# Early attention steps: middle score group sent through the unclipped-exponential path with a second buffer, and most V row copies moved from VectorE to ScalarE

A Trainium2 kernel in raw Bass, reviewed for correctness before it was run.

## The reference

~~~python
import numpy as np
import jax
import jax.numpy as jnp
def _softmax(x, axis=-1):
    return jax.nn.softmax(x, axis=axis)
def _gelu(x):
    return jax.nn.gelu(x, approximate=True)
def _silu(x):
    return jax.nn.silu(x)
def _sigmoid(x):
    return jax.nn.sigmoid(x)
def _layernorm(x, axis=-1, eps=1e-05):
    m = jnp.mean(x, axis=axis, keepdims=True)
    v = jnp.var(x, axis=axis, keepdims=True)
    return (x - m) / jnp.sqrt(v + eps)
def _scatter_add(tgt, idx, src, axis=0):
    return tgt.at[idx].add(src)
def _segment_sum(src, seg, n):
    return jax.ops.segment_sum(src, seg, n)
kernel_name = 'mk_macaron_d1_jaxref_r8_beb9ea'
def setup_inputs(seed: int=0):
    np.random.seed(seed)
    _w = jnp.asarray
    def _L0_attn_setup():
        import jax, jax.numpy as jnp
        import numpy as np
        D_MODEL = 128
        N_HEAD = 16
        HEAD_DIM = D_MODEL // N_HEAD
        EPS = 1e-06
        B, T = (4, 128)
        def _eml(x, agg, eps=EPS):
            return jnp.log(jnp.abs(x) + eps) - jnp.log(agg + eps)
        def _split_heads(t):
            b, s, _ = t.shape
            return t.reshape(b, s, N_HEAD, HEAD_DIM).transpose(0, 2, 1, 3)
        key = jax.random.key(seed)
        k0, k1, k2, k3 = jax.random.split(key, 4)
        x = jax.random.normal(k0, (B, T, D_MODEL), dtype=jnp.float32)
        bound = 0.1 / np.sqrt(D_MODEL)
        w_qkv = jax.random.uniform(k1, (3 * D_MODEL, D_MODEL), jnp.float32, -bound, bound)
        w_ky = jax.random.uniform(k2, (D_MODEL, D_MODEL), jnp.float32, -bound, bound)
        w_proj = jax.random.uniform(k3, (D_MODEL, D_MODEL), jnp.float32, -bound, bound)
        return {'x': x, 'w_qkv': w_qkv, 'w_ky': w_ky, 'w_proj': w_proj}
    _L0_attn_in = _L0_attn_setup()
    def _L0_ffn_setup():
        import jax, jax.numpy as jnp
        import numpy as np
        S, N, D, F, E = (256, 8, 128, 512, 8)
        STD = 0.02
        key = jax.random.key(seed)
        ks = jax.random.split(key, 5)
        x = jax.random.normal(ks[0], (S, N, D), dtype=jnp.float32)
        Wg = jax.random.normal(ks[1], (E, D), dtype=jnp.float32) * STD
        W1 = jax.random.normal(ks[2], (E, F, D), dtype=jnp.float32) * STD
        b1 = jnp.zeros((E, F), dtype=jnp.float32)
        W2 = jax.random.normal(ks[3], (E, D, F), dtype=jnp.float32) * STD
        b2 = jnp.zeros((E, D), dtype=jnp.float32)
        return {'x': x, 'Wg': Wg, 'W1': W1, 'b1': b1, 'W2': W2, 'b2': b2}
    _L0_ffn_in = _L0_ffn_setup()
    _d = {'L0_attn_x': _L0_attn_in['x'], 'L0_attn_w_qkv': _L0_attn_in['w_qkv'], 'L0_attn_w_ky': _L0_attn_in['w_ky'], 'L0_attn_w_proj': _L0_attn_in['w_proj'], 'L0_ffn_Wg': _L0_ffn_in['Wg'], 'L0_ffn_W1': _L0_ffn_in['W1'], 'L0_ffn_b1': _L0_ffn_in['b1'], 'L0_ffn_W2': _L0_ffn_in['W2'], 'L0_ffn_b2': _L0_ffn_in['b2']}
    _x0 = _d['L0_attn_x']
    _d['L0_attn_x'] = jax.random.normal(jax.random.fold_in(jax.random.key(seed), 1), (4, 512, 128), dtype=_x0.dtype)
    del _x0
    return _d
def reference(L0_attn_x, L0_attn_w_qkv, L0_attn_w_ky, L0_attn_w_proj, L0_ffn_Wg, L0_ffn_W1, L0_ffn_b1, L0_ffn_W2, L0_ffn_b2):
    def _L0_attn_ref(x, w_qkv, w_ky, w_proj):
        import jax, jax.numpy as jnp
        import numpy as np
        D_MODEL = 128
        N_HEAD = 16
        HEAD_DIM = D_MODEL // N_HEAD
        EPS = 1e-06
        B, T = (4, 128)
        def _eml(x, agg, eps=EPS):
            return jnp.log(jnp.abs(x) + eps) - jnp.log(agg + eps)
        def _split_heads(t):
            b, s, _ = t.shape
            return t.reshape(b, s, N_HEAD, HEAD_DIM).transpose(0, 2, 1, 3)
        b, t, _ = x.shape
        qkv = x @ w_qkv.T
        q, k, v = jnp.split(qkv, 3, axis=-1)
        q, k, v = (_split_heads(q), _split_heads(k), _split_heads(v))
        scale = 1.0 / np.sqrt(HEAD_DIM)
        L = jnp.einsum('bhqd,bhkd->bhqk', q, k) * scale
        mask = jnp.tril(jnp.ones((t, t), dtype=L.dtype))[None, None]
        k_y = _split_heads(x @ w_ky.T)
        L_y = jnp.einsum('bhqd,bhkd->bhqk', q, k_y) * scale
        agg = jnp.sum(jnp.exp(jnp.clip(L_y, -15.0, 15.0)) * mask, axis=-1, keepdims=True) + EPS
        r = _eml(L, agg)
        w = jax.nn.softplus(r) * mask
        A = w / (jnp.sum(w, axis=-1, keepdims=True) + EPS)
        out = jnp.einsum('bhqk,bhkd->bhqd', A, v)
        out = out.transpose(0, 2, 1, 3).reshape(b, t, D_MODEL)
        return out @ w_proj.T
    def _L0_ffn_ref(x, Wg, W1, b1, W2, b2):
        import jax, jax.numpy as jnp
        import numpy as np
        S, N, D, F, E = (256, 8, 128, 512, 8)
        STD = 0.02
        scores = jnp.einsum('snd,ed->sne', x, Wg)
        prob = jax.nn.softmax(scores, axis=-1)
        top1_idx = jnp.argmax(prob, axis=-1)
        top1_prob = jnp.take_along_axis(prob, top1_idx[..., None], axis=-1)[..., 0]
        y = jnp.zeros_like(x)
        n_experts = Wg.shape[0]
        for e in range(n_experts):
            h = jax.nn.gelu(jnp.einsum('snd,fd->snf', x, W1[e]) + b1[e], approximate=False)
            ye = jnp.einsum('snf,df->snd', h, W2[e]) + b2[e]
            mask = (top1_idx == e)[..., None]
            y = y + jnp.where(mask, ye * top1_prob[..., None], 0.0)
        return y
    x = L0_attn_x
    x = x + 0.5 * _L0_ffn_ref(_layernorm(x, axis=-1), L0_ffn_Wg, L0_ffn_W1, L0_ffn_b1, L0_ffn_W2, L0_ffn_b2)
    x = x + _L0_attn_ref(_layernorm(x, axis=-1), L0_attn_w_qkv, L0_attn_w_ky, L0_attn_w_proj)
    x = x + 0.5 * _L0_ffn_ref(_layernorm(x, axis=-1), L0_ffn_Wg, L0_ffn_W1, L0_ffn_b1, L0_ffn_W2, L0_ffn_b2)
    return x
_drawn_inputs = setup_inputs
def setup_inputs(seed=0):
    import zlib
    import numpy as np
    out = dict(_drawn_inputs(seed))
    spreads = {'L0_ffn_b1': (0.0, 0.8), 'L0_ffn_b2': (0.0, 0.457)}
    factors = {'L0_attn_w_qkv': 8.0,
     'L0_attn_w_ky': 8.0,
     'L0_attn_w_proj': 8.0,
     'L0_ffn_Wg': 2.965,
     'L0_ffn_W1': 5.925,
     'L0_ffn_W2': 5.367}
    for name, (base, spread) in spreads.items():
        noise = np.random.default_rng([zlib.crc32(name.encode()), seed]).standard_normal(out[name].shape)
        drawn = base * np.exp(spread * noise) if base else spread * noise
        out[name] = jnp.asarray(drawn.astype(out[name].dtype))
    for name, factor in factors.items():
        out[name] = (out[name] * factor).astype(out[name].dtype)
    return out
~~~

## The kernel before

This version passed the check below.

Parts that the change does not touch are left out, as marked.

~~~python
import numpy as np
import concourse.bass as bass
from concourse import mybir
from contextlib import ExitStack
P = 128
NT = 16
NB, TB = 4, 4
SEQ = TB * P
E, F = 8, 512
FC = F // P
W1_W = F + FC
RING = 4
FETCHED, FASTER = 4, 7
NS = NT + E - 1
H, HD = 16, 8
HP = H // 2
TERMS = 3
Q_TERMS = (0, 0, 1, 1, 0, 2, 1, 2)
K_TERMS = (0, 1, 0, 1, 2, 0, 2, 1)
PRODUCTS = len(Q_TERMS)
KROWS = HD * PRODUCTS
SQRT, EXP_AND_LN, GELU = 3, 6, 10
EPS = 1e-6
LN_EPS = 1e-5
SCALE = float(1.0 / np.sqrt(HD))
CLIP = 15.0 / SCALE
MASKED = -3.0e4
EXP_MOST, EXP_LEAST = float(np.exp(15.0)), float(np.exp(-15.0))
STEPS = NB * HP
LAG = HP + 4
SEG_J = ((0,), (3, 1), (2,))
SEG_N = (512, 512, 256)
SEG_MASK = (128, 0, 128)
Y_TILES = (((3, 0),), ((2, 0), (0, 384)), ((1, 0),))
Y_N = (512, 512, 256)
Y_MASK = (0, 128, 256)
Y_EXPS = (2, 6, 8)
DIRECT = (1, 2)
QUERY_PARTS = 4
QUAD = 32
PJ_BANK = 4
SLOTS = (slice(0, 2), slice(2, 4), slice(4, 6))
TWO_SLOTS = LAG
AV_BANK = 6
QV_BANK = 6
WEIGH_TILES = (0, 1, 3, 2)
AO_COL = 256
J_OFF = {0: 0, 3: 512, 1: 640, 2: 1024}
HEAD_W = 1280
STACK_DMAS = 16 * PRODUCTS
A_AT = HP - 1
R_AT = A_AT + 1
Q_AT = R_AT + 1
C_AT = LAG + HP - 1
V_AT = C_AT + 1
N_AT = LAG + HP + 1
T_AT = N_AT + 1
P_AT = T_AT + 1
X_AT = P_AT + 1
END_STEP = (NB - 1) * HP + X_AT + 2
LN_PARTS = ((0, 0, 2), (0, 2, 4), (1, 0, 1), (1, 1, 4), (2, 0, 3), (2, 3, 4))
PROJECTIONS = ((0, 0), (1, 0), (2, 0), (0, 1), (1, 1), (2, 1), (0, 2), (0, 3), (1, 2), (1, 3), (2, 2), (2, 3))
STACKS = ((0, 1), (1, 2), (2, 3), (3, 4), (4, 5), (5, 6), (6, 8), (8, 10), (10, 12))
FIRST_PROJECTIONS = 3
FIRST_ROWS = 2
LN_EARLY = (NB - 1) * HP + N_AT
TURN_AT = ((NB - 1) * HP + Q_AT + 8, (NB - 1) * HP + Q_AT + 9, STEPS + LAG - 1, (NB - 1) * HP + X_AT)
MIDDLE = (1, 2)
ROUTE_TILES = ((0, 8), (8, 16)), ((0, 8), (8, 16))
SCORE_BANKS, RANK_BANKS, INDEX_BANK, COEF_BANK = ((2, 3), (3, 2)), ((4, 5), (5, 4)), 2, 3
ROW_PARTS = ((0, 6), (6, 12), (12, 16))
TURN_BANK = ((0, 1, 0, 1), (0, 1, 0, 7), (7, 7, 0, 1))
def part_no(r, i):
    return r * len(ROUTE_TILES[0]) + i + 1
def leaving(v):
    return v - 3 if v % 2 == 1 and 0 <= v - 3 < STEPS else None
def fills_before(s):
    return 3 * min(s, STEPS) + 3 * max(0, min(s - LAG, STEPS))
def a_fill(s, g):
    return fills_before(s) + (2 * g + 1 if s >= LAG else g)
def b_fill(v, g):
    return fills_before(v + LAG) + (2 * g if v + LAG < STEPS else g)
FILLS = [(kind, s - (LAG if kind else 0), g) for s in range(STEPS + LAG) for g in range(3)
         for kind in (1, 0) if 0 <= s - (LAG if kind else 0) < STEPS]
def direct(s, g):
    return s >= LAG and g in DIRECT
def by_act(v, g):
    return v + LAG < STEPS and g == 2
def dve_reads(n):
    return sum(not (by_act if kind else direct)(s, g) for kind, s, g in FILLS[:n + 1])
def exps_before(s):
    return 8 * min(s, LAG) + 2 * max(s - LAG, 0)
def directs_before(s):
    return len(DIRECT) * max(s - LAG, 0)
def slot(n):
    return n % 2 if n < 3 * TWO_SLOTS else (n + 2) % 3
def ao_fill(v):
    return b_fill(v, 2) if v < STEPS else fills_before(v + LAG)
def ao_shared(v):
    return v + 3 + LAG >= STEPS
def ao_bank(v):
    return 2 * slot(ao_fill(v + 3)) if ao_shared(v) else AV_BANK
HEADS_IN = {ao_fill(v + 3): v + 2 for v in range(0, STEPS, 2) if ao_shared(v)}
def build(nc, x_in, wattn_in, wg_in, w1_in, w2_in, b2_in, out):
    f32, bf16, u32, i32 = mybir.dt.float32, mybir.dt.bfloat16, mybir.dt.uint32, mybir.dt.int32
    ALU, ACT, AX = mybir.AluOpType, mybir.ActivationFunctionType, mybir.AxisListType.X
    ds = bass.ds
    ctx = ExitStack()
    with ctx:
        def sb(name, shape, dt=f32):
            return ctx.enter_context(nc.sbuf_tensor(name, shape, dt))
        def sem(name):
            return ctx.enter_context(nc.semaphore(name))
        X = sb("X", [P, NT, P])
        R1 = sb("R1", [P, 8192])
        W1 = R1[:, 0:RING * W1_W].rearrange("p (r n) -> p r n", r=RING)
        W2 = R1[:, RING * W1_W:RING * W1_W + E * F]
        XN2 = R1[:, 0:2048].rearrange("p (n d) -> p n d", n=NT)
        XNT2 = R1[:, 2048:4096]
        REM = R1[:, 4096:5120].rearrange("p (r n) -> p r n", r=2)
        WB = R1[:, 0:5120].rearrange("p (r n) -> p r n", r=2)
        QP3 = R1[:, 5120:5888].bitcast(bf16).rearrange("p (t n) -> p t n", t=TERMS)
        AOT = R1[:, 5888:6400]
        AO = R1[:, 6400:6976].rearrange("p (i h c) -> p i h c", i=TB, h=H)
        NUM = R1[:, 6976:7488].rearrange("p (i h c) -> p i h c", i=TB, h=H)
        OT = R1[:, 7488:8000]
        QREM = OT
        stats = R1[:, 8000:8096].rearrange("p (n s) -> p n s", n=NT)
        mv = R1[:, 8096:8128].rearrange("p (n s) -> p n s", n=NT)
        lnt = R1[:, 8128:8192].rearrange("p (k n) -> p k n", k=4)
        R2 = sb("R2", [P, 4608])
        R2W = R2[:, :].rearrange("p (r n) -> p r n", r=3)[:, 0:3:2, 0:HEAD_W]
        VS = R2[:, HEAD_W:1536].rearrange("p (k h c) -> p k h c", k=2, h=H)
# ... lines 134 to 136 left out
        QS, YS, KS = stacks[:, 0], stacks[:, 1], stacks[:, 2]
        XSF = R3[:, 0:NT * 2 * P]
        XS = XSF.rearrange("p (t d) -> p t d", t=NT)
        XT = R3[:, 18048:18048 + NT * P]
        TC = R3[:, 20992:20992 + NT * TERMS * NS // 2].bitcast(bf16)\
# ... lines 142 to 144 left out
        RH = R3[:, 22528:23552].bitcast(bf16).rearrange("p (n r) -> p n r", n=NT)
        TH = R3[:, 23552:23552 + NT * NT // 2].bitcast(bf16).rearrange("p (n t) -> p n t", n=NT)
        TI = R3[:, 23680:23680 + NT * NT].bitcast(bf16).rearrange("p (n k t) -> p n k t", n=NT, k=2)
        SH = R3[:, 23936:23936 + NT * NS // 2].bitcast(bf16).rearrange("p (n s) -> p n s", n=NT)
        HT = R3[:, 8960:9984].rearrange("p (r n) -> p r n", r=2)
# ... lines 150 to 166 left out
        QT = sb("QT", [P, NT, P])
        VF = sb("V", [P, NT * H * (HD + 1) + QUAD])
        V = VF[:, 0:NT * H * (HD + 1)].rearrange("p (n h c) -> p n h c", n=NT, h=H)
        QPS = sb("QPS", [P, 2, HP, SEQ], bf16)
        QB = QPS[:, 0, :, :].rearrange("p q n -> p (q n)")[:, 0:TERMS * 2 * SEQ]\
            .rearrange("p (t n) -> p t n", t=TERMS)
        LATE = R1[:, 5888:7424].bitcast(bf16).rearrange("p (t n) -> p t n", t=TERMS)
        SP3 = (LATE, R2B[:, 0], R2B[:, 2], QB, LATE, R2B[:, 0])
        CL3 = sb("CL3", [P, 2, SEQ])
        CL = [CL3] + [R2[:, 1536 + a:1536 + a + 2 * n].rearrange("p (r n) -> p r n", r=2)
                      for a, n in ((0, 4 * P), (8 * P, 2 * P))]
        WA = sb("WA", [P, 5, P])
        WH = sb("WH", [P, 2, P])
        WG = sb("WG", [P, E])
        WC = sb("WC", [P, E])
        shift = sb("shift", [P, NT])
        ident = sb("ident", [P, P])
        tri = sb("tri", [P, P])
        ones = sb("ones", [P, P])
        MA = sb("MA", [P, SEQ + P])
        MB = sb("MB", [P, 5 * P], i32)
# ... lines 188 to 204 left out
        PS = ctx.enter_context(nc.psum_tensor("PS", [P, 8, 512], f32))
        rows_d = nc.dram_tensor("rows_d", (NT * P, 2 * P), f32, kind="Internal").ap()
        x_d = nc.dram_tensor("x_d", (NT * P, P), f32, kind="Internal").ap()
# ... lines 208 to 262 left out
        s_qc = sem("q_copied")
        s_vc = sem("v_copied")
        s_pa = sem("ly_ready")
        s_e = sem("exp_summed")
        s_qsc = sem("q_scaled")
        s_qt = sem("scaled_q_transposed")
# ... lines 269 to 278 left out
        s_clip = sem("exps_clipped_and_masked")
        s_asum = sem("clipped_exps_summed")
        s_ln = sem("ln_done")
        s_av = sem("av_done")
# ... lines 283 to 299 left out
        s_ot = sem("attn_out_transposed")
        s_otc = sem("attn_out_t_copied")
        s_pr = sem("attn_projected")
        s_out = sem("output_stored")
        aggf = agg[:, :, :, :].rearrange("p i par s -> p (i par s)")
        WCOL = (0, 2, 3)
        def weights(v):
            return (WB[:, 0].rearrange("p (r n) -> p r n", r=2), WB[:, 1].rearrange("p (r n) -> p r n", r=2),
                    R2W)[v % 3]
        def stack_rows(t):
            return slice(t, P, PRODUCTS)
        def spread(a, axis, n):
            shape = list(a.shape)
            shape[axis] = n
            return a.broadcast_to(shape)
        def ckf(b):
            return ck[:, b % 2, :, :].rearrange("p i h -> p (i h)")
        block = ctx.enter_context(nc.Block())
        def rows_of(terms, term):
            return [t for t in range(len(terms)) if terms[t] == term]
        @block.sync
        def _(sp):
# ... lines 322 to 416 left out
        def _(pool):
# ... lines 418 to 490 left out
            def fetch_in_slot(r, t):
                n, k = divmod(t - FASTER, 4)
                if t == FETCHED:
                    pool.wait_ge(s_px, r * NT + 1)
                elif t < FASTER:
                    pool.wait_ge(s_up, r * NS + t - FETCHED)
                elif k == 0:
                    pool.wait_ge(s_y, r * NS + 3 * n + 1)
                elif k == 1:
                    pool.wait_ge(s_vx, r * NT + 3 * n + 4)
                elif k == 2:
                    pool.wait_ge(s_px, r * NT + 3 * n + 5)
                else:
# ... lines 504 to 526 left out
            for m in range(2):
                pool.tensor_copy(WH[:, m, :].rearrange("p (half r q) -> p half r q", half=2, r=2 * HD),
                                 WA[:, WCOL[m], :].rearrange("p (r half q) -> p half r q", half=2, r=2 * HD))\
                    .then_inc(s_wh, 1)
            scatter_back(0)
            def term_of(m, term):
                return SP3[m // 2][:, term, m % 2 * SEQ:(m % 2 + 1) * SEQ]
            def second_term(m):
                pool.wait_ge(s_rem, m + 1)
                pool.tensor_copy(term_of(m, 1), REM[:, m % 2, :]).then_inc(s_mid, 1)
            def third_term(m):
                pool.wait_ge(s_mid, m + 1)
                pool.tensor_tensor(term_of(m, 2), REM[:, m % 2, :], term_of(m, 1), ALU.subtract).then_inc(s_lo, 1)
            def agg_sums(b):
                pool.wait_ge(s_e, exps_before((b + 1) * HP))
                if b:
                    pool.wait_ge(s_asum, directs_before((b + 1) * HP))
                a = agg[:, :, :, b * HP:(b + 1) * HP].rearrange("p i par s -> p (i par) s")
                by_pair = [rt[:, k, :].rearrange("p (i s) -> p i s", s=HP) for k in range(2)]
                link(pool.tensor_scalar(by_pair[0], a, 2.0, 5 * EPS, ALU.mult, ALU.add))
                pool.tensor_scalar(by_pair[1], a, 3 * EPS, None, ALU.add).then_inc(s_apre, 1)
            def scale_q(b):
                t4 = rt[:, 1, :]
                pool.wait_ge(s_arec, b + 1)
                link(pool.tensor_scalar(t4, t4, SCALE, None, ALU.mult))
                for i in range(TB):
                    q = QT[:, b * TB + i, :].rearrange("p (par d pair) -> p par d pair", par=2, d=HD)
                    r = spread(t4[:, i * H:(i + 1) * H].rearrange(
                        "p (par o pair) -> p par o pair", par=2, o=1), 2, HD)
                    pool.tensor_tensor(q, q, r, ALU.mult).then_inc(s_qsc, 1)
            def query_part(b, part):
# ... lines 558 to 568 left out
            def value_sums(b):
                if b == 0:
                    for i in (2, 3, 8):
                        pool.wait_ge(s_stk[i], STACK_DMAS)
                    pool.wait_ge(s_vc, NT)
                else:
                    pool.wait_ge(s_cv, b)
                of = [V[:, b * TB + i, :, 0:HD] for i in range(3)]
                pool.tensor_tensor(VS[:, 0], of[0], of[1], ALU.add).then_inc(s_vs1, 1)
                pool.wait_ge(s_vs1, b + 1)
# ... lines 579 to 598 left out
            def normalise(b):
# ... lines 600 to 603 left out
                if b == NB - 1:
                    pool.tensor_tensor(numf, numf, aof[:, :, 0:HD], ALU.add).then_inc(s_sum, 1)
                    return
                den = rt[:, 5, :]
                pool.tensor_tensor(den, den, aof[:, :, HD], ALU.add).then_inc(s_den, 1)
                link(pool.tensor_tensor(numf, numf, aof[:, :, 0:HD], ALU.add))
                pool.wait_ge(s_drec, b + 1)
                pool.tensor_tensor(numf, numf, spread(den.rearrange("p (n o) -> p n o", o=1), 2, HD),
                                   ALU.mult).then_inc(s_num, 1)
            def clip_and_mask(s, g):
                n = directs_before(s) + g
                pool.wait_ge(s_exq, n)
                link(pool.tensor_scalar(CL[g][:, :, :], CL[g][:, :, :], EXP_MOST, EXP_LEAST, ALU.min, ALU.max))
                if g == 1:
                    diagonal = CL[1][:, :, 2 * P:4 * P].rearrange("p r (j k) -> p r j k", j=2)
                    pattern = [[0, 2], [0, 2], [-1, P]]
                else:
                    diagonal = CL[2][:, :, P:2 * P]
                    pattern = [[0, 2], [-1, P]]
                pool.affine_select(out=diagonal, in_=diagonal, compare_op=ALU.is_ge, fill=0.0, base=0,
                                   pattern=pattern, channel_multiplier=1).then_inc(s_clip, 1)
            def lower_triangle(v):
                pool.wait_ge(s_ln, 2 * v + 2)
                diagonal = weights(v)[:, :, J_OFF[2]:J_OFF[2] + P]
                pool.affine_select(out=diagonal, in_=diagonal, compare_op=ALU.is_ge, fill=0.0, base=0,
                                   pattern=[[0, 2], [1, P]], channel_multiplier=-1).then_inc(s_low, 1)
            def terms(s):
# ... lines 631 to 634 left out
                if 0 < s < A_AT:
                    second_term(m)
                    third_term(m)
                elif s == A_AT:
                    second_term(m)
                elif s == R_AT:
                    third_term(m - 1)
                    second_term(m)
                elif s == Q_AT:
                    third_term(m - 1)
                    second_term(m)
                    third_term(m)
            for s in range(END_STEP):
                if 0 < s - LAG <= STEPS - LAG:
                    lower_triangle(s - LAG - 1)
                for b in range(NB):
                    at = s - b * HP
                    if at == (R_AT if b else A_AT):
                        agg_sums(b)
                    if at == R_AT and not LAG <= s < STEPS:
                        scale_q(b)
                    if at == Q_AT + (b in MIDDLE):
                        scaled_q_terms(b)
                    if at == (C_AT - 4 if b else C_AT - 5):
                        value_sums(b)
                    if at == V_AT:
                        key_counts(b)
                    if at == N_AT and s >= STEPS:
                        normalise(b)
                terms(s)
                for b in range(NB):
                    at = s - b * HP
                    if b in MIDDLE:
                        if at in (Q_AT + 2, Q_AT + 3, Q_AT + 4, Q_AT + 6):
                            query_part(b, min(at - Q_AT - 2, QUERY_PARTS - 1))
                    elif at == Q_AT:
                        for part in range(QUERY_PARTS):
                            query_part(b, part)
                if LAG <= s < STEPS:
                    for g in DIRECT:
                        clip_and_mask(s, g)
                    for b in range(NB):
                        at = s - b * HP
# ... lines 678 to 688 left out
        def _(act):
# ... lines 690 to 698 left out
            def copy_xnt(k, b0, b1, xnt):
                for g in range(b0, b1):
                    act.wait_ge(s_tp, NB * k + g + 1)
                    act.activation(xnt[:, g * SEQ:(g + 1) * SEQ], PS[:, TURN_BANK[k][g], :], ACT.Copy)\
                        .then_inc(s_xnt, 1)
            def normal_rows(n0, n1, norms):
                act.wait_ge(s_nb, norms)
                for n in range(n0, n1):
                    act.activation(XN1[:, n, :], X[:, n, :], ACT.Identity, bias=shift[:, n:n + 1],
                                   scale=lnt[:, 2, n:n + 1]).then_inc(s_xn, 1)
            def gelu(r, s, k):
                act.wait_ge(s_up, s + (r * NS + 1))
                for c in range(FC):
                    if c == 0 and (not isinstance(s, int) or s >= 2):
                        act.wait_ge(s_dn, s + (r * NS - 1))
                    last = act.activation(HT[:, k % 2, c * P:(c + 1) * P],
# ... lines 715 to 717 left out
            def ffn(r):
                act.wait_ge(s_shr, r + 1)
                act.activation(ex, ex, ACT.Exp).then_inc(s_ex, 1)
                act.wait_ge(s_th, r + 1)
                act.activation(TI[:, :, 0, :], TH, ACT.Identity, scale=number[:, 0:1]).then_inc(s_tin, 1)
                act.wait_ge(s_pos, r + 1)
                for k in range(RING):
# ... lines 725 to 746 left out
            def first_term(m):
# ... lines 748 to 753 left out
                if u == 5:
                    for i in (2, 3):
                        act.wait_ge(s_stk[i], STACK_DMAS)
                act.activation(SP3[u][:, 0, c * SEQ:(c + 1) * SEQ], PS[:, PJ_BANK + c, :], ACT.Copy)\
                    .then_inc(s_hi, 1)
            def second_term(m):
                u, c = m // 2, m % 2
                act.wait_ge(s_rem, m + 1)
                act.activation(SP3[u][:, 1, c * SEQ:(c + 1) * SEQ], REM[:, c, :], ACT.Copy)\
                    .then_inc(s_mid, 1)
            def q_rows(t):
                act.wait_ge(s_qv, t + 1)
                act.activation(QT[:, 2 * t:2 * t + 2, :],
                               PS[:, QV_BANK + t % 2, :]
                               .rearrange("p (n c) -> p n c", n=2)[:, :, 0:P],
                               ACT.Copy).then_inc(s_qc, 1)
            def first_keys(term, ready):
                act.wait_ge(ready, 2)
                for t in rows_of(K_TERMS, term):
                    act.dma_start(YS[stack_rows(t), 0:HP // 2, 0:SEQ], SP3[0][0:P // 2, term, SEQ:2 * SEQ])\
                        .then_inc(s_stk0[1], 16)
            deviations(2)
            copy_xnt(1, 0, 1, XNT2)
            first_term(0)
            deviations(3)
            first_term(1)
# ... lines 780 to 785 left out
            def after(s):
                if s == 0:
                    for t in range(FIRST_ROWS):
                        q_rows(t)
                    first_term(2)
                if s == 2:
                    copy_xnt(1, 3, 4, XNT2)
                if s + FIRST_PROJECTIONS < len(PROJECTIONS):
                    first_term(s + FIRST_PROJECTIONS)
                if FIRST_ROWS <= s < NT // 2:
                    q_rows(s)
                if not LAG <= s < STEPS - 1:
                    late(s)
            def late(s):
                for b in range(NB):
                    if s == b * HP + T_AT:
                        act.wait_ge(s_ot, b + 1)
                        act.wait_ge(s_qlo, min(b + 2, NB))
                        act.activation(OT, PS[:, 7, :], ACT.Copy).then_inc(s_otc, 1)
            def exponentials(s, g):
                act.wait_ge(s_read, dve_reads(a_fill(s, g)))
                for i, at in Y_TILES[g]:
                    for par in range(2):
                        e = CL[g][:, par, at:at + (i + 1) * P]
                        act.activation(e, e, ACT.Exp, scale=SCALE,
                                       accum_out=aggf[:, ds(s + (2 * i + par) * STEPS, 1)])\
                            .then_inc(s_e, 1)
            def logs(v, part):
                act.wait_ge(s_read, dve_reads(b_fill(v, (0, 2)[part])))
                if part == 1 and by_act(v, 2):
                    act.wait_ge(s_mag, v + 1)
                w = weights(v)[:, :, (0, SEQ)[part]:(SEQ, HEAD_W)[part]]
                act.activation(w, w, ACT.Ln, bias=1.0, scale=1.0).then_inc(s_ln, 1)
            def direct_exponentials(s, g):
                act.wait_ge(s_pa, 6 * s + 2 * (g + 1))
                if s == LAG:
                    act.wait_ge(s_e, exps_before(LAG))
                else:
                    act.wait_ge(s_asum, directs_before(s - 1) + g)
                act.activation(CL[g][:, :, :], PS[:, SLOTS[slot(a_fill(s, g))], 0:Y_N[g]], ACT.Exp, scale=SCALE)\
                    .then_inc(s_exq, 1)
            def magnitudes(v):
                act.wait_ge(s_pb, 6 * v + 6)
                if v < 3:
                    act.wait_ge(s_read, dve_reads(b_fill(v, 0)))
                else:
                    act.wait_ge(s_av, TB * ((v - 3) // 2) + 4)
                act.activation(weights(v)[:, :, 2 * SEQ:HEAD_W], PS[:, SLOTS[slot(b_fill(v, 2))], 0:SEG_N[2]],
                               ACT.Abs).then_inc(s_mag, 1)
            def scaled_q(b):
                act.wait_ge(s_qt, b + 1)
                act.wait_ge(s_qps, STACK_DMAS * b)
                act.activation(QP3[:, 0, :], PS[:, 7, :], ACT.Copy).then_inc(s_qhi, 1)
            def av_out(v):
                act.wait_ge(s_av, TB * (v // 2 + 1))
                if v == 0:
                    act.wait_ge(s_stk[7], STACK_DMAS)
                else:
                    act.wait_ge(s_aotp, v // 2)
                act.activation(AOT, PS[:, AV_BANK, :], ACT.Copy).then_inc(s_aot, 1)
            for s in range(END_STEP):
                v = s - LAG
                if LAG <= s < STEPS:
                    for b in MIDDLE:
                        if s - b * HP == Q_AT + 1:
                            scaled_q(b)
                    if leaving(v) is not None:
                        av_out(leaving(v))
                    if v:
                        logs(v - 1, 1)
                    logs(v, 0)
                    if s > LAG:
                        late(s - 1)
                    direct_exponentials(s, 1)
                    exponentials(s, 0)
                    magnitudes(v)
                    direct_exponentials(s, 2)
                else:
                    if s > STEPS and leaving(v) is not None:
                        av_out(leaving(v))
                    if 1 <= v <= STEPS:
                        logs(v - 1, 1)
                    if 0 <= v < STEPS:
                        logs(v, 0)
                if s < LAG:
                    for g in range(3):
                        exponentials(s, g)
                after(s)
                for b in range(2):
                    if s == TURN_AT[b]:
                        copy_xnt(2, b, b + 1, XNT1)
                if s == TURN_AT[2] + 1:
                    copy_xnt(2, 2, 3, XNT1)
                if s == LN_EARLY:
                    deviations(4)
                if s == LN_EARLY + 1:
# ... lines 882 to 889 left out
        def _(dve):
# ... lines 891 to 968 left out
            def slot_map(r):
                count = PS[:, RANK_BANKS[r][-1], NT * E:NT * E + E]
                link(dve.tensor_tensor(bsm, over_n(count, E), lower8[:, :, :], ALU.mult))
                dve.reduce_sum(bst, bsm, axis=AX).then_inc(s_bst, 1)
                dve.wait_ge(s_bst, r + 1)
                link(dve.tensor_tensor(firstm, oh[:, 0:NT, :], over_n(bst), ALU.mult))
# ... lines 975 to 1066 left out
            def remainder(m):
# ... lines 1068 to 1071 left out
                dve.tensor_tensor(REM[:, c, :], PS[:, PJ_BANK + c, :], SP3[u][:, 0, c * SEQ:(c + 1) * SEQ],
                                  ALU.subtract).then_inc(s_rem, 1)
            def v_rows(t):
                dve.wait_ge(s_qc, t + 1)
                for k in range(2):
                    dve.tensor_copy(V[:, 2 * t + k, :, 0:HD],
                                    PS[:, QV_BANK + t % 2, k * 2 * P + P:(k + 1) * 2 * P].rearrange(
                                        "p (h c) -> p h c", h=H)).then_inc(s_vc, 1)
            def last_term(m):
                u, c = m // 2, m % 2
# ... lines 1082 to 1089 left out
            remainder(0)
            inverse(3)
            remainder(1)
            for m in range(2):
                last_term(m)
            normal_rows(3, XN2)
            def clip_scores(s, g):
                n = Y_N[g]
                dve.wait_ge(s_pa, 6 * s + 2 * (g + 1))
                if s:
                    dve.wait_ge(s_e, exps_before(s - 1) + Y_EXPS[g])
                mask = MA[:, Y_MASK[g]:Y_MASK[g] + n].rearrange("p (o n) -> p o n", o=1)
                dve.scalar_tensor_tensor(
                    out=CL[g][:, :, :], in0=PS[:, SLOTS[slot(a_fill(s, g))], 0:n], scalar=-CLIP,
                    in1=spread(mask, 1, 2), op0=ALU.max, op1=ALU.min).then_inc(s_read, 1)
            def abs_scores(v, g):
                n, at = SEG_N[g], 512 * g
                dve.wait_ge(s_pb, 6 * v + 2 * (g + 1))
                if v == 2 and g == 0:
                    for i in (2, 3, 4, 5, 8):
                        dve.wait_ge(s_stk[i], STACK_DMAS)
                elif v >= 3:
                    dve.wait_ge(s_av, TB * ((v - 3) // 2) + (1, 3, 4)[g])
                mask = MB[:, SEG_MASK[g]:SEG_MASK[g] + n].rearrange("p (o n) -> p o n", o=1)
                dve.tensor_tensor(
                    weights(v)[:, :, at:at + n].bitcast(i32),
                    PS[:, SLOTS[slot(b_fill(v, g))], 0:n].bitcast(i32),
                    spread(mask, 1, 2), ALU.bitwise_and).then_inc(s_read, 1)
            def direct_sums(s, g):
                dve.wait_ge(s_clip, directs_before(s) + g)
                for i, at in Y_TILES[g]:
                    last = dve.reduce_sum(agg[:, i, :, s:s + 1].rearrange("p r o -> p (r o)"),
                                          CL[g][:, :, at:at + (i + 1) * P], axis=AX)
                last.then_inc(s_asum, 1)
            def heads_out(v):
                dve.wait_ge(s_aotp, v // 2 + 1)
                w = 2 * (HD + 1)
                bank = ao_bank(v)
                for par in range(2):
                    at = v % HP * (HD + 1) + par * HP * (HD + 1)
                    dve.tensor_copy(
                        AO.rearrange("p i h c -> p i (h c)")[:, :, at:at + w],
                        PS[:, bank, AO_COL:AO_COL + TB * 2 * w].rearrange("p (i r) -> p i r", i=TB)
                        [:, :, par * w:(par + 1) * w]).then_inc(s_ao, 1)
            def v_prefix(b):
# ... lines 1135 to 1138 left out
                dve.tensor_tensor(NUM.rearrange("p i h c -> p (i h) c"),
                                  PS[:, 7, :].rearrange("p (h c) -> p h c", c=HD),
                                  over_e(ckf(b), HD), ALU.mult).then_inc(s_vp, 1)
            def scaled_q_terms(b):
                if b not in MIDDLE:
                    dve.wait_ge(s_qt, b + 1)
                    if b:
# ... lines 1146 to 1149 left out
            def after(s):
                for b in range(NB):
                    at = s - b * HP
                    if at == R_AT:
                        dve.wait_ge(s_apre, b + 1)
                        dve.reciprocal(rt[:, 0:2, :], rt[:, 0:2, :]).then_inc(s_arec, 1)
                    if at == Q_AT and b not in MIDDLE:
                        scaled_q_terms(b)
                m = s - 1 + FIRST_PROJECTIONS
                if s == 1:
                    remainder(2)
                    dve.wait_ge(s_c, 9)
                    for t in range(FIRST_ROWS):
                        v_rows(t)
                if s and m < len(PROJECTIONS):
                    remainder(m)
                if FIRST_ROWS < s <= NT // 2:
                    v_rows(s - 1)
                for b in range(NB):
                    at = s - b * HP
                    if at == V_AT:
                        v_prefix(b)
                    if b == NB - 1 and at == N_AT:
                        dve.wait_ge(s_dpre, 1)
                        dve.wait_ge(s_ao, HP * NB)
                        den = rt[:, 5, :]
                        link(dve.tensor_tensor(den, den, AO.rearrange("p i h c -> p (i h) c")[:, :, HD],
                                               ALU.add))
                        dve.reciprocal(den, den).then_inc(s_drec, 1)
                        numf = NUM.rearrange("p i h c -> p (i h) c")
                        dve.wait_ge(s_sum, 1)
                        dve.wait_ge(s_drec, NB)
                        dve.tensor_tensor(numf, numf, over_e(den, HD), ALU.mult).then_inc(s_num, 1)
                    if b and at == X_AT:
                        residual(b)
# ... lines 1185 to 1194 left out
            def full_step(s):
# ... lines 1196 to 1200 left out
                if v:
                    direct_sums(s - 1, 1)
                for b in range(NB - 1):
                    if s - b * HP == N_AT + 1:
                        den_reciprocal(b)
                if v and s % HP == 0:
                    direct_sums(s - 1, 2)
                clip_scores(s, 0)
                between(s, 0)
                abs_scores(v, 1)
                if v and s % HP:
                    direct_sums(s - 1, 2)
                between(s, 1)
                if leaving(v) is not None:
                    heads_out(leaving(v))
                after(s)
# ... lines 1217 to 1226 left out
            for s in range(END_STEP):
# ... lines 1228 to 1232 left out
                    continue
                if s == STEPS:
                    direct_sums(s - 1, 1)
                    direct_sums(s - 1, 2)
                for g in range(3):
                    if 0 <= v < STEPS:
                        abs_scores(v, g)
                    if g == 2 and leaving(v) is not None:
                        heads_out(leaving(v))
                    if s < STEPS:
                        clip_scores(s, g)
                    between(s, g)
                after(s)
                if s == LN_EARLY - 1:
                    variance(4)
                if s == LN_EARLY:
                    inverse(4)
                    route_scores(1, 0)
            variance(5)
# ... lines 1252 to 1258 left out
        def _(pe):
            def turn(k, g):
# ... lines 1261 to 1266 left out
                for j in range(TB):
# ... lines 1268 to 1270 left out
                    last = pe.transpose(PS[:, TURN_BANK[k][g], j * P:(j + 1) * P],
                                        (XN2 if k == 1 else X)[:, n, :], ident[:, :])
                last.then_inc(s_tp, 1)
            def gate(r, i, n0, n1):
                for n in range(n0, n1):
# ... lines 1276 to 1281 left out
            def ranks(r, i):
# ... lines 1283 to 1287 left out
                for n in range(end - 1):
                    first = max(n + 1, n0)
                    last = pe.matmul(PS[:, RANK_BANKS[r][i], first * E:end * E], onesb[:, :],
                                     spread(oh[:, n:n + 1, :], 1, end - first), start=False,
# ... lines 1292 to 1298 left out
            def slot_tokens(r):
                pe.wait_ge(s_ti, r + 1)
                pe.wait_ge(s_tin, r + 1)
                for k, (n0, n1) in enumerate(ROW_PARTS):
                    pe.wait_ge(s_rh, len(ROW_PARTS) * r + k + 1)
                    for n in range(n0, n1):
                        last = pe.matmul(PS[:, INDEX_BANK, 0:2 * NT], RH[:, n, :],
# ... lines 1306 to 1384 left out
            def q_v_rows(t):
                if t >= 2:
                    pe.wait_ge(s_qc, t - 1)
                    pe.wait_ge(s_vc, 2 * (t - 1))
                if t == 3:
                    pe.wait_ge(s_xnt, 2 * NB)
# ... lines 1391 to 1409 left out
            def slot_free(n):
# ... lines 1411 to 1413 left out
                elif n >= 2:
                    before = n - (2 if n < 3 * TWO_SLOTS else 3)
                    kind, of, g = FILLS[before]
                    if kind == 0 and direct(of, g):
                        pe.wait_ge(s_exq, directs_before(of) + g)
                    elif kind == 1 and by_act(of, g):
                        pe.wait_ge(s_mag, of + 1)
# ... lines 1421 to 1493 left out
            def after(s):
                if s != 1 and s + FIRST_PROJECTIONS < len(PROJECTIONS):
                    project(s + FIRST_PROJECTIONS)
                if s == 2:
                    pe.wait_ge(s_qc, 2)
                    pe.wait_ge(s_vc, 4)
                    turn(1, NB - 1)
                if FIRST_ROWS <= s < NT // 2:
                    q_v_rows(s)
                if s == NT // 2 + 1:
                    pe.wait_ge(s_qc, NT // 2)
                    pe.wait_ge(s_vc, NT)
                for b in range(NB):
                    at = s - b * HP
# ... lines 1508 to 1613 left out
def kernel(L0_attn_x, L0_attn_w_qkv, L0_attn_w_ky, L0_attn_w_proj, L0_ffn_Wg, L0_ffn_W1, L0_ffn_b1,
# ... lines 1615 to 1636 left out
    args = [nc.dram_tensor(n, a.shape, mybir.dt.from_np(a.dtype), kind="ExternalInput").ap()
            for n, a in arrays.items()]
    out = nc.dram_tensor("out", (NT * P, P), mybir.dt.float32, kind="ExternalOutput").ap()
# ... lines 1640 to 1643 left out
~~~

## The change

VectorE is loaded in the first attention steps, so group 1 of steps 1 to 6 skips its PSUM clip. ScalarE exponentiates that group straight out of PSUM, GPSIMD clips and masks the exponentials, and VectorE only sums them, as already happens from step `LAG` on. Steps 4 and 6 place their exponentials in `CL1B`, over the spent `XN2`, so that consecutive steps do not wait for each other's sums. The V row copies from `t = 2` on move to ScalarE behind `q_rows`, and the counting helpers are rewritten to derive semaphore targets from `direct`.

~~~diff
--- before.py
+++ after.py
@@ -33,10 +33,11 @@
 SEG_MASK = (128, 0, 128)
 Y_TILES = (((3, 0),), ((2, 0), (0, 384)), ((1, 0),))
 Y_N = (512, 512, 256)
 Y_MASK = (0, 128, 256)
-Y_EXPS = (2, 6, 8)
 DIRECT = (1, 2)
+EARLY = range(1, HP - 1)
+SECOND_HOME = (4, 6)
 QUERY_PARTS = 4
 QUAD = 32
 PJ_BANK = 4
 SLOTS = (slice(0, 2), slice(2, 4), slice(4, 6))
@@ -82,17 +83,20 @@
     return fills_before(v + LAG) + (2 * g if v + LAG < STEPS else g)
 FILLS = [(kind, s - (LAG if kind else 0), g) for s in range(STEPS + LAG) for g in range(3)
          for kind in (1, 0) if 0 <= s - (LAG if kind else 0) < STEPS]
 def direct(s, g):
-    return s >= LAG and g in DIRECT
+    return s >= LAG and g in DIRECT or s in EARLY and g == 1
 def by_act(v, g):
     return v + LAG < STEPS and g == 2
 def dve_reads(n):
     return sum(not (by_act if kind else direct)(s, g) for kind, s, g in FILLS[:n + 1])
+def exps_through(s, g):
+    return sum(2 * len(Y_TILES[k]) for u in range(s + 1) for k in range(3)
+               if not direct(u, k) and (u < s or k <= g))
 def exps_before(s):
-    return 8 * min(s, LAG) + 2 * max(s - LAG, 0)
+    return exps_through(s - 1, 2)
 def directs_before(s):
-    return len(DIRECT) * max(s - LAG, 0)
+    return sum(direct(u, g) for u in range(s) for g in range(3))
 def slot(n):
     return n % 2 if n < 3 * TWO_SLOTS else (n + 2) % 3
 def ao_fill(v):
     return b_fill(v, 2) if v < STEPS else fills_before(v + LAG)
@@ -174,8 +178,9 @@
         SP3 = (LATE, R2B[:, 0], R2B[:, 2], QB, LATE, R2B[:, 0])
         CL3 = sb("CL3", [P, 2, SEQ])
         CL = [CL3] + [R2[:, 1536 + a:1536 + a + 2 * n].rearrange("p (r n) -> p r n", r=2)
                       for a, n in ((0, 4 * P), (8 * P, 2 * P))]
+        CL1B = R1[:, 0:8 * P].rearrange("p (r n) -> p r n", r=2)
         WA = sb("WA", [P, 5, P])
         WH = sb("WH", [P, 2, P])
         WG = sb("WG", [P, E])
         WC = sb("WC", [P, E])
@@ -305,8 +310,10 @@
         WCOL = (0, 2, 3)
         def weights(v):
             return (WB[:, 0].rearrange("p (r n) -> p r n", r=2), WB[:, 1].rearrange("p (r n) -> p r n", r=2),
                     R2W)[v % 3]
+        def exps_of(s, g):
+            return CL1B if g == 1 and s in SECOND_HOME else CL[g]
         def stack_rows(t):
             return slice(t, P, PRODUCTS)
         def spread(a, axis, n):
             shape = list(a.shape)
@@ -538,10 +545,9 @@
                 pool.wait_ge(s_mid, m + 1)
                 pool.tensor_tensor(term_of(m, 2), REM[:, m % 2, :], term_of(m, 1), ALU.subtract).then_inc(s_lo, 1)
             def agg_sums(b):
                 pool.wait_ge(s_e, exps_before((b + 1) * HP))
-                if b:
-                    pool.wait_ge(s_asum, directs_before((b + 1) * HP))
+                pool.wait_ge(s_asum, directs_before((b + 1) * HP))
                 a = agg[:, :, :, b * HP:(b + 1) * HP].rearrange("p i par s -> p (i par) s")
                 by_pair = [rt[:, k, :].rearrange("p (i s) -> p i s", s=HP) for k in range(2)]
                 link(pool.tensor_scalar(by_pair[0], a, 2.0, 5 * EPS, ALU.mult, ALU.add))
                 pool.tensor_scalar(by_pair[1], a, 3 * EPS, None, ALU.add).then_inc(s_apre, 1)
@@ -612,14 +618,15 @@
                                    ALU.mult).then_inc(s_num, 1)
             def clip_and_mask(s, g):
                 n = directs_before(s) + g
                 pool.wait_ge(s_exq, n)
-                link(pool.tensor_scalar(CL[g][:, :, :], CL[g][:, :, :], EXP_MOST, EXP_LEAST, ALU.min, ALU.max))
+                e = exps_of(s, g)
+                link(pool.tensor_scalar(e[:, :, :], e[:, :, :], EXP_MOST, EXP_LEAST, ALU.min, ALU.max))
                 if g == 1:
-                    diagonal = CL[1][:, :, 2 * P:4 * P].rearrange("p r (j k) -> p r j k", j=2)
+                    diagonal = e[:, :, 2 * P:4 * P].rearrange("p r (j k) -> p r j k", j=2)
                     pattern = [[0, 2], [0, 2], [-1, P]]
                 else:
-                    diagonal = CL[2][:, :, P:2 * P]
+                    diagonal = e[:, :, P:2 * P]
                     pattern = [[0, 2], [-1, P]]
                 pool.affine_select(out=diagonal, in_=diagonal, compare_op=ALU.is_ge, fill=0.0, base=0,
                                    pattern=pattern, channel_multiplier=1).then_inc(s_clip, 1)
             def lower_triangle(v):
@@ -661,8 +668,10 @@
                         key_counts(b)
                     if at == N_AT and s >= STEPS:
                         normalise(b)
                 terms(s)
+                if s in EARLY:
+                    clip_and_mask(s, 1)
                 for b in range(NB):
                     at = s - b * HP
                     if b in MIDDLE:
                         if at in (Q_AT + 2, Q_AT + 3, Q_AT + 4, Q_AT + 6):
@@ -766,8 +775,13 @@
                 act.activation(QT[:, 2 * t:2 * t + 2, :],
                                PS[:, QV_BANK + t % 2, :]
                                .rearrange("p (n c) -> p n c", n=2)[:, :, 0:P],
                                ACT.Copy).then_inc(s_qc, 1)
+            def v_rows(t):
+                for k in range(2):
+                    act.activation(V[:, 2 * t + k, :, 0:HD],
+                                   PS[:, QV_BANK + t % 2, k * 2 * P + P:(k + 1) * 2 * P].rearrange(
+                                       "p (h c) -> p h c", h=H), ACT.Copy).then_inc(s_vc, 1)
             def first_keys(term, ready):
                 act.wait_ge(ready, 2)
                 for t in rows_of(K_TERMS, term):
                     act.dma_start(YS[stack_rows(t), 0:HP // 2, 0:SEQ], SP3[0][0:P // 2, term, SEQ:2 * SEQ])\
@@ -793,8 +807,9 @@
                 if s + FIRST_PROJECTIONS < len(PROJECTIONS):
                     first_term(s + FIRST_PROJECTIONS)
                 if FIRST_ROWS <= s < NT // 2:
                     q_rows(s)
+                    v_rows(s)
                 if not LAG <= s < STEPS - 1:
                     late(s)
             def late(s):
                 for b in range(NB):
@@ -817,13 +832,18 @@
                 w = weights(v)[:, :, (0, SEQ)[part]:(SEQ, HEAD_W)[part]]
                 act.activation(w, w, ACT.Ln, bias=1.0, scale=1.0).then_inc(s_ln, 1)
             def direct_exponentials(s, g):
                 act.wait_ge(s_pa, 6 * s + 2 * (g + 1))
-                if s == LAG:
-                    act.wait_ge(s_e, exps_before(LAG))
+                if s == LAG or s == EARLY[0]:
+                    act.wait_ge(s_e, exps_before(s))
+                elif s == SECOND_HOME[0]:
+                    act.wait_ge(s_tp, 2 * NB)
+                elif s in EARLY:
+                    act.wait_ge(s_asum, directs_before(s - (2 if s > SECOND_HOME[0] else 1)) + 1)
                 else:
                     act.wait_ge(s_asum, directs_before(s - 1) + g)
-                act.activation(CL[g][:, :, :], PS[:, SLOTS[slot(a_fill(s, g))], 0:Y_N[g]], ACT.Exp, scale=SCALE)\
+                act.activation(exps_of(s, g)[:, :, :], PS[:, SLOTS[slot(a_fill(s, g))], 0:Y_N[g]], ACT.Exp,
+                               scale=SCALE)\
                     .then_inc(s_exq, 1)
             def magnitudes(v):
                 act.wait_ge(s_pb, 6 * v + 6)
                 if v < 3:
@@ -868,9 +888,12 @@
                     if 0 <= v < STEPS:
                         logs(v, 0)
                 if s < LAG:
                     for g in range(3):
-                        exponentials(s, g)
+                        if direct(s, g):
+                            direct_exponentials(s, g)
+                        else:
+                            exponentials(s, g)
                 after(s)
                 for b in range(2):
                     if s == TURN_AT[b]:
                         copy_xnt(2, b, b + 1, XNT1)
@@ -1095,10 +1118,10 @@
             normal_rows(3, XN2)
             def clip_scores(s, g):
                 n = Y_N[g]
                 dve.wait_ge(s_pa, 6 * s + 2 * (g + 1))
-                if s:
-                    dve.wait_ge(s_e, exps_before(s - 1) + Y_EXPS[g])
+                if s and not direct(s - 1, g):
+                    dve.wait_ge(s_e, exps_through(s - 1, g))
                 mask = MA[:, Y_MASK[g]:Y_MASK[g] + n].rearrange("p (o n) -> p o n", o=1)
                 dve.scalar_tensor_tensor(
                     out=CL[g][:, :, :], in0=PS[:, SLOTS[slot(a_fill(s, g))], 0:n], scalar=-CLIP,
                     in1=spread(mask, 1, 2), op0=ALU.max, op1=ALU.min).then_inc(s_read, 1)
@@ -1118,9 +1141,9 @@
             def direct_sums(s, g):
                 dve.wait_ge(s_clip, directs_before(s) + g)
                 for i, at in Y_TILES[g]:
                     last = dve.reduce_sum(agg[:, i, :, s:s + 1].rearrange("p r o -> p (r o)"),
-                                          CL[g][:, :, at:at + (i + 1) * P], axis=AX)
+                                          exps_of(s, g)[:, :, at:at + (i + 1) * P], axis=AX)
                 last.then_inc(s_asum, 1)
             def heads_out(v):
                 dve.wait_ge(s_aotp, v // 2 + 1)
                 w = 2 * (HD + 1)
@@ -1162,10 +1185,10 @@
                     for t in range(FIRST_ROWS):
                         v_rows(t)
                 if s and m < len(PROJECTIONS):
                     remainder(m)
-                if FIRST_ROWS < s <= NT // 2:
-                    v_rows(s - 1)
+                if s - 1 in EARLY:
+                    direct_sums(s - 1, 1)
                 for b in range(NB):
                     at = s - b * HP
                     if at == V_AT:
                         v_prefix(b)
@@ -1238,9 +1261,9 @@
                     if 0 <= v < STEPS:
                         abs_scores(v, g)
                     if g == 2 and leaving(v) is not None:
                         heads_out(leaving(v))
-                    if s < STEPS:
+                    if s < STEPS and not direct(s, g):
                         clip_scores(s, g)
                     between(s, g)
                 after(s)
                 if s == LN_EARLY - 1:
~~~

## The check

The check is the build for the chip, then a run in the instruction-level simulator with its race detector on. The run must end, and the outputs must be finite and agree with the reference within bounds. The ways it can end:

A. it passes
B. a data race: two accesses to the same memory (SBUF, PSUM or DRAM) that nothing orders, a PSUM bank conflict among them
C. a semaphore race: a wait that different increments can meet, or an increment or clear that is not ordered with a wait and can change what the wait sees
D. deadlock or hang: instructions wait on each other for ever, whether the build finds the cycle, the simulator stops, or the run times out
E. NaN or inf turns up in an output or on the way
F. wrong values: finite, but they differ from the reference by more than the check allows
G. a read of memory that was never written or still holds another tile's data, or an access out of bounds
H. the build refuses the kernel: no space, an operand or instruction that the hardware rules do not allow, or a check of the builder such as low-precision accumulation
I. the chip stops the program with an error

## The review, before the run

**Counts.** `EARLY` is 1..6.
- `directs_before` gives 0 at s=1, 1 at s=2, 6 at s=7..12, 8 at s=13 and 46 at s=32. VectorE issues 6 + 20·2 = 46 `s_asum` increments, which matches `agg_sums(3)`.
- `exps_through` counts 8 for step 0, 4 for each of steps 1..6, 8 for each of steps 7..11, then 2 per step. `exps_before(8)` is 40 and `exps_before(LAG)` is 72, equal to what `exponentials` increments.
- `s_exq`, `s_clip` and `s_asum` each have one producing engine, in program order. The offset `+ g` is right for a lone g=1 in `EARLY` and for the pair from `LAG` on.
- `dve_reads` and the PE's `slot_free` both consult `direct`. `clip_scores` is skipped by the same predicate, so `s_read` agrees.

**Reuse of `CL[1]` and `CL1B`, by step of `direct_exponentials(s, 1)`.**
- s=1 waits `s_e` ≥ 8, which is all of step 0.
- s=2 and s=3 wait `s_asum` ≥ 1 and ≥ 2, the sums of the previous step.
- s=4 is the first use of `CL1B` and waits `s_tp` ≥ 8.
- s=5 waits 3, the sum of step 3, the last user of `CL[1]`.
- s=6 waits 4, the sum of step 4, the last user of `CL1B`.
- s=12 waits `s_e` ≥ 72, and s=13 waits 7 and 8.

**What `CL1B` covers.** It is `R1[:, 0:1024]`, token tiles 0..7 of `XN2`. Its readers are the k=1 transposes, finished once `s_tp` is 8. `XNT2` starts at 2048 and `REM` at 4096, so neither overlaps. The next owner is `weights(0)` at step 12. VectorE writes columns 0..1023 there, after its own sum of step 6. That sum is also closed by `s_asum` → `agg_sums(0)` → `s_apre`, which VectorE awaits in `after(8)`. ScalarE's `magnitudes(0)` begins at column 1024.

**Least trusted place.** `clip_scores(7, 1)` drops its wait because `direct(6, 1)` holds. Step 6 used `CL1B`, so the last user of `CL[1]` is step 5. VectorE ran `direct_sums(5, 1)` in `after(6)`, behind `s_clip` ≥ 5, so the ScalarE and GPSIMD writes are ordered. What remains is a write after an older read on the same in-order engine, with another instruction between. No same-engine read-after-write arises.

**V rows.** `s_vc` now has two producers.
- PE `after(2)` waits `s_vc` ≥ 4 before `q_v_rows(2)`, and ScalarE's `v_rows(2)` follows `s_qv` ≥ 3. All four VectorE increments therefore precede the first ScalarE one, and later thresholds (6, 8, …, 16) are unambiguous.
- VectorE's `s_c` ≥ 9 wait reaches ScalarE along the same chain.
- Banks 6 and 7 are refilled only after `s_qc` and `s_vc`. From `t = 2` on, `q_rows` and `v_rows` share one engine, so they cannot collide in a bank.
- VectorE no longer observes `s_qc` for t ≥ 2. GPSIMD's `scale_q(1..3)` is still behind the `q_rows` writes through `agg_sums` (`s_e`) and `value_sums` (`s_vc` ≥ 16).

**Deadlock.** ScalarE at step 3 waits for VectorE `after(3)`. That needs `clip_scores(3, 2)` (fill 11, freed by fill 9, a VectorE read) and `remainder(5)` (ScalarE `after(2)`). It also needs GPSIMD's clip of step 2, behind `terms(2)`, which needs `remainder(4)`. Every edge points to earlier work. `agg_sums(0)` at GPSIMD step 7 needs `direct_sums(6, 1)` in `after(7)`. That needs the step 6 clip, already issued, and `remainder(9)`, which needs ScalarE's `first_term(9)` in `after(6)` and earlier GPSIMD terms.

**Numerics.** Clamping after the exponential equals clamping before it. The diagonal blocks at 256 and 384 match `Y_TILES[1]`. Scores are around 1, so nothing overflows. The ScalarE copy into V is fp32 with matching shapes. `agg` columns are written once each, by either `accum_out` or the sum.

A 88%, B 5%, C 2%, D 2%, E 0.5%, F 1%, G 0.5%, H 0.5%, I 0.5%.

Forecast: A

## The result

The version failed with a data race.

~~~text
RaceCondition: Single-core race (core 0)
WRITE(R2) without proper synchronization with prior op READ(R2) which is DVE instruction #245, but this WRITE is only synchronized with DVE instructions through #243.
Prior Instruction I-3435 : DVE TensorReduce wait:S[exps_clipped_and_masked]>=5 out=[dt.float32@agg_set+133:[[256, 128], [32, 2]]] in=[dt.float32@R2_set+1536:[[4608, 128], [512, 2], [1, 384]]] op=AluOpType.add axis=AxisListType.X 
Current Instruction I-3441 : DVE TensorScalarPtr wait:S[ly_ready]>=46 out=[dt.float32@R2_set+1536:[[4608, 128], [1, 1024]]] in=[dt.float32@PS_set:[[4096, 128], [1, 1024]], -42.42640687119285, dt.float32@MA_set+128:[[640, 128], [0, 2], [1, 512]]] op0=AluOpType.max reverse0=False op1=AluOpType.min reverse1=False apply_transpose=False is_tensor_scalar_addr=False is_scalar_tensor_tensor=True is_tensor_tensor_scan=False negate_second_output=False  update:S[score_slots_read]++1
~~~

## The repair

A later version passed the same check. Against the failing version:

~~~diff
--- before.py
+++ after.py
@@ -1115,18 +1115,20 @@
             remainder(1)
             for m in range(2):
                 last_term(m)
             normal_rows(3, XN2)
             def clip_scores(s, g):
                 n = Y_N[g]
                 dve.wait_ge(s_pa, 6 * s + 2 * (g + 1))
                 if s and not direct(s - 1, g):
                     dve.wait_ge(s_e, exps_through(s - 1, g))
+                elif s:
+                    dve.wait_ge(s_asum, directs_before(s - 2) + 1)
                 mask = MA[:, Y_MASK[g]:Y_MASK[g] + n].rearrange("p (o n) -> p o n", o=1)
                 dve.scalar_tensor_tensor(
                     out=CL[g][:, :, :], in0=PS[:, SLOTS[slot(a_fill(s, g))], 0:n], scalar=-CLIP,
                     in1=spread(mask, 1, 2), op0=ALU.max, op1=ALU.min).then_inc(s_read, 1)
             def abs_scores(v, g):
                 n, at = SEG_N[g], 512 * g
                 dve.wait_ge(s_pb, 6 * v + 2 * (g + 1))
                 if v == 2 and g == 0:
                     for i in (2, 3, 4, 5, 8):
~~~

## Why

The two instructions in the message can be placed by arithmetic.

The prior one waits for `exps_clipped_and_masked` ≥ 5. `direct_sums` waits for `directs_before(s) + g` with g = 1, so `directs_before(s)` is 4 and s is 5. The output offset agrees: `agg` has 256 values per partition, and tile i = 2 of step 5 lies at 2·64 + 5 = 133. The read of 384 columns at `R2` + 1536 is the `(2, 0)` entry of `Y_TILES[1]`. So it is the first of the two `reduce_sum` calls of `direct_sums(5, 1)`, reading `CL[1]`.

The current one waits for `ly_ready` ≥ 46. That is `6 * s + 2 * (g + 1)` with s = 7 and g = 1, so it is `clip_scores(7, 1)`. It writes all 1024 columns of `CL[1]`.

Step 6 lies between them, but it uses `CL1B`, because `SECOND_HOME` is (4, 6). The last user of `CL[1]` before step 7 is therefore VectorE's own sum of step 5, issued in `after(6)` by `if s - 1 in EARLY: direct_sums(s - 1, 1)`.

The old `clip_scores` always waited for `s_e` when s > 0. That sufficed because the last user of the buffer was then ScalarE's in-place exponential. The new condition `if s and not direct(s - 1, g):` drops the wait at s = 7, g = 1, and nothing replaces it. Only the `s_pa` wait remains.

That wait does not reach far enough in the printed lines. `a_fill(7, 1)` is fill 22, and `slot_free` looks back two fills to fill 20, which is (6, 2), read by `clip_scores(6, 2)`. VectorE issues that clip before `after(6)`. The `s_e` wait of `clip_scores(7, 0)` reaches ScalarE's step 6 group 0. ScalarE passes that before its own `s_asum` wait for step 6, which in any case asks only for 4. So the write is ordered behind VectorE work just before the sum and not behind the sum, which fits "only synchronized with DVE instructions through #243" against #245. Lines left out prevent a count of which instruction #243 is.

The second `reduce_sum` of step 5 reads the rest of `CL[1]` and is no better ordered. The message names only the first.

The repair adds two lines: `elif s:` and `dve.wait_ge(s_asum, directs_before(s - 2) + 1)`. At s = 7 the target is `directs_before(5) + 1` = 5, the increment that `last.then_inc(s_asum, 1)` puts on the second `reduce_sum` of step 5. VectorE now waits for that sum to complete before overwriting its input, so the pair is ordered by a real completion and the complaint is not merely hidden. The wait cannot deadlock on its own, since the increment comes from an earlier VectorE instruction.

In the printed calls the branch is reached only at s = 7, g = 1. Steps 2 to 6 skip group 1 through `not direct(s, g)`, and `full_step` as printed clips only group 0.

The repair changes nothing else. With it alone the check passed, so the V copies on ScalarE, the rewritten counters, `CL1B` and the ScalarE and GPSIMD waits needed no change.

## On a chip

Probably only the checker objects, though no run shows a chip. The Trainium skill's page "VectorE: DVE Perf Modes" measures stale data for same-engine read-after-write, and one intervening VectorE instruction removes it; here the hazard is a write after a read, and the second `reduce_sum` and `clip_scores(7, 0)` stand between. That page gives no measurement for write-after-read, so safety on silicon is an inference from the in-order queue.

## The review in hindsight

The review found the exact pair. Under "Least trusted place" it wrote that `clip_scores(7, 1)` drops its wait, that the last user of `CL[1]` is step 5, and that VectorE summed it in `after(6)`.

The step that went wrong is the dismissal: "What remains is a write after an older read on the same in-order engine, with another instruction between. No same-engine read-after-write arises." It assumed that program order on one engine counts as ordering for the race detector, and that only read-after-write needs a semaphore.

The review had handled the twin case more carefully. For `weights(0)` over `CL1B` it did not stop at VectorE writing after its own sum of step 6, but followed `s_asum` → `agg_sums(0)` → `s_apre` back to a VectorE wait. The same question at step 7 has no answer: the chain through `s_apre` arrives in `after(8)`, one step late, and fill 22's look-back ends at `clip_scores(6, 2)`, before the sum.

The code also shows VectorE waiting on its own results, as in `dve.wait_ge(s_bst, r + 1)` after its own `reduce_sum`, a sign that same-engine order was not being taken for granted. The counts and reuse waits that it listed are consistent with the repaired version passing.

## What to carry to other kernels

When a change moves the last use of a buffer from one engine to another, look again at every later writer's wait: a wait that was right for the old user may have to be replaced, not just dropped. Check the first trip after the special range, where the old path resumes on a buffer that the new path used. In a kernel with manual semaphores, do not close a write-after-read between two compute instructions of the same engine by program order; find the semaphore chain from the reader's completion to the writer, or an explicit drain between them, because the race detector asks for one or the other.
